# A change to a kernel

A Trainium2 kernel in raw Bass. Each change is traced through the code before it is run; then its result is given, and at the end why.

## The kernel

This version passes the check below. Parts that the changes do not touch are left out, as marked.

~~~python
from contextlib import ExitStack
import concourse.bass as bass
from concourse import mybir
P = 128
F32 = mybir.dt.float32
F32R = mybir.dt.float32r
ALU = mybir.AluOpType
ACT = mybir.ActivationFunctionType
AX = mybir.AxisListType
EPS = 1e-5
def flamingo_gated_block(
    nc: bass.Bass,
    x: bass.AP,
    ctx_in: bass.AP,
    g_xattn: bass.AP,
    g_ffn: bass.AP,
    Wq: bass.AP,
    bq: bass.AP,
    Wkv: bass.AP,
    bkv: bass.AP,
    Wo: bass.AP,
    bo: bass.AP,
# ... lines 23 to 29 left out
):
    B, L, D = x.shape
    M, C = ctx_in.shape[1:]
    ROUNDS, _, E = Wg.shape
    F = W1.shape[2]
    H = 16
    DH = D // H
    SCALE = float(DH) ** -0.5
    HQ = 32 // DH
    NQ = P // 32
    VW = DH + 2
    HS = 3
    PT = -(-H * M // P)
    N = B * L
    CH = 512
    NC = N // CH
    TC = CH // P
    NF = F // P
    BG = B // TC
    STEPS = ROUNDS * NC
    HM = HQ * M
    GATE_OPS = 11
    assert L == P and D == P and H == HQ * NQ and N % CH == 0 and F == NF * P and B % TC == 0
    tiles = [min(P, H * M - P * c) for c in range(PT)]
    head0 = [min(P * c // M, H - HS) for c in range(PT)]
    assert all((P * c + n - 1) // M < h + HS for c, (n, h) in enumerate(zip(tiles, head0)))
    TG = [(0, 4), (4, 8), (8, PT)]
    PVS = [(0, 3), (3, 6), (6, 8), (8, PT)]
    assert M <= P and C <= P and TC * M <= CH and F == CH and NF == 4 and STEPS == B
    with ExitStack() as stack:
        def sb(name, shape, dt=F32):
            return stack.enter_context(nc.sbuf_tensor(name, shape, dt))
        def sem(name):
            return stack.enter_context(nc.semaphore(name))
        ps = stack.enter_context(nc.psum_tensor("ps", [P, 8, CH], F32))
        ident = sb("ident", [P, P])
        head_at = sb("head_at", [P, NQ, HQ])
        head_mask = sb("head_mask", [P, HQ])
        before = sb("before", [P, E, E])
        after = sb("after", [P, E, E])
# ... lines 70 to 72 left out
        NCOL = E * NF + E + 2
# ... lines 74 to 102 left out
        xn = sb("xn", [P, B, D])
# ... lines 104 to 108 left out
        k_hi = sb("k_hi", [P, 2, HQ * M], F32R)
        k_lo = sb("k_lo", [P, 2, HQ * M], F32R)
        row_head = sb("row_head", [P, PT, H])
        v_st = sb("v_st", [P, 2, PT, HS * VW])
        shifted = sb("shifted", [P, NQ, HM])
        prob = sb("prob", [P, H * M])
        probT = sb("probT", [P, PT, L])
        mx = sb("mx", [P, H])
        rden = sb("rden", [P, H])
        o_n = sb("o_n", [P, D])
        oT_sb = sb("oT_sb", [P, L])
        cur = sb("cur", [P, N])
        xnT = cur
        lga = sb("lga", [P, TC, E])
        lg = sb("lg", [P, TC, E])
        beat_ge = sb("beat_ge", [P, TC, E, E])
        beat_gt = sb("beat_gt", [P, TC, E, E])
# ... lines 126 to 129 left out
        th = sb("th", [P, TC, E])
        wgt = sb("wgt", [P, TC, E])
        cw = sb("cw", [P, TC, E])
        out_sb = xn
        attention = ExitStack()
        def early(name, shape, dt=F32):
            return attention.enter_context(nc.sbuf_tensor(name, shape, dt))
        pick_f = early("pick_f", [M, H + 1, M])
        pick = early("pick", [M, (H + 1) * M], F32R)
        vaug = early("vaug", [M, B, H, VW])
        v_hi = early("v_hi", [M, B, H, VW], F32R)
        v_lo = early("v_lo", [M, B, H, VW], F32R)
        v_blk = early("v_blk", [P, PT, B, HS * VW])
        ctx_sb = early("ctx_sb", [M, B, C])
        ctxT = early("ctxT", [C, B * M])
        attention.close()
        contrib = sb("contrib", [P, 2, CH])
        cwb_sb = sb("cwb_sb", [P, 2, CH])
        x_lo = sb("x_lo", [P, CH], F32R)
# ... lines 149 to 163 left out
        cols_ready = sem("cols_ready")
        headmask_ready = sem("headmask_ready")
        tg_ready = sem("tg_ready")
        ones_ready = sem("ones_ready")
        bn_step = sem("bn_step")
        mv_ready = sem("mv_ready")
        veps_ready = sem("veps_ready")
# ... lines 171 to 177 left out
        v_stage = sem("v_stage")
        v_split = sem("v_split")
# ... lines 180 to 188 left out
        exp_done = sem("exp_done")
        pt_done = sem("pt_done")
        pt_moved = sem("pt_moved")
        pv_done = sem("pv_done")
        rden_done = sem("rden_done")
        on_done = sem("on_done")
        oT_done = sem("oT_done")
        oT_moved = sem("oT_moved")
        wo_done = sem("wo_done")
        x1_done = sem("x1_done")
        st_done = sem("st_done")
# ... lines 200 to 219 left out
        fin_done = sem("fin_done")
        SC = 0
        TB = 4
        OB = ps[:, 6, 0:H * VW]
        OT = ps[:, 7, 0:L]
        AO = ps[:, 7, L:L + D]
        YB = 4
        CWB = ps[:, 6, :]
        LG = ps[:, 7, 0:TC * ROUNDS * 2 * E]
        LG_N = ROUNDS * 2 * E
        WS = E * F // B
        J_W, J_CTX, J_K, J_V = 0, 1, 1 + BG, 1 + 2 * BG
        J_XN, J_Q = 1 + 3 * BG, 1 + 4 * BG
        J_VF = 1 + 5 * BG
        JOBS = J_VF + PT
        on_dve = [J_V <= j < J_XN or J_VF <= j for j in range(JOBS)]
        NG = len(TG)
        def moved(eng, j):
            n = sum(d == on_dve[j] for d in on_dve[:j + 1])
            eng.wait_ge(pre_dve if on_dve[j] else pre_act, n)
        def bank(j):
            return ps[:, j % 8, :]
        COLS = bank(J_CTX)[:, TC * M:TC * M + NCOL]
        x_v = x.rearrange("b l d -> l b d")
# ... lines 244 to 248 left out
        def _(sp):
            sp.dma_start(wq_in[:, :], Wq).then_inc(wproj_ld, 16)
            sp.dma_start(wk_in[:, :], kv_v[0].rearrange("h d c -> h d c")).then_inc(wproj_ld, 16)
            sp.dma_start(wv_in[:, :], kv_v[1].rearrange("h d c -> h d c")).then_inc(wproj_ld, 16)
            sp.dma_start(wo_in[:, :], Wo).then_inc(wproj_ld, 16)
            for c in range(BG):
                sp.dma_start(x_sb[:, TC * c:TC * c + TC, :],
                             x_v[:, TC * c:TC * c + TC, :]).then_inc(x_in[c], 16)
            sp.dma_start(wg_in[:, :, :], Wg.rearrange("r h e -> h r e")).then_inc(moe_ld, 16)
            sp.dma_start(w1_in[:, :].rearrange("h (e f) -> h e f", e=E),
                         W1.rearrange("e h f -> h e f")).then_inc(moe_ld, 16)
            sp.dma_start(w2_in[:, :].rearrange("p (e k h) -> p e k h", e=E, k=NF),
                         W2.rearrange("e (k p) h -> p e k h", p=P)).then_inc(moe_ld, 16)
            for c in range(NC):
                sp.wait_ge(fin_done, c + 1)
                sp.dma_start(out_v[:, TC * c:TC * c + TC, :],
                             out_sb[:, TC * c:TC * c + TC, :]).then_inc(out_st, 16)
            sp.wait_ge(out_st, 16 * NC)
        @block.gpsimd
        def _(pool):
# ... lines 269 to 296 left out
            def rstd_of(n):
                pool.wait_ge(mv_ready, B * n)
                nc.gpsimd.tensor_scalar(veps[:, :], mv[:, :, 1], EPS, None, ALU.add).then_inc(veps_ready, 1)
                pool.wait_ge(veps_ready, n)
                nc.gpsimd.tensor_tensor(rstd[:, :], veps[:, :], minus_half[:, :], ALU.pow).then_inc(rstd_ready, 1)
            rstd_of(1)
            headm = head_mask[:, :].unsqueeze(2).to_broadcast([P, HQ, M])
            def stage_k(b, s, first=False):
                if not first:
                    pool.wait_ge(scores_done, 2 * b - 2)
                pool.wait_ge(k_stage, 3 * b)
                kb = kT[:, bass.ds(b * M, M)].unsqueeze(1).to_broadcast([P, HQ, M])
                nc.gpsimd.tensor_tensor(k_f[:, :, :], kb, headm, ALU.mult).then_inc(k_stage, 1)
                nc.gpsimd.tensor_tensor(k_hi[:, s, :].rearrange("p (h m) -> p h m", m=M), kb, headm,
                                        ALU.mult).then_inc(k_stage, 1)
                pool.wait_ge(k_stage, 3 * b + 2)
                nc.gpsimd.tensor_tensor(k_lo[:, s, :], k_f[:, :, :].rearrange("p h m -> p (h m)"), k_hi[:, s, :].bitcast(F32),
                                        ALU.subtract).then_inc(k_stage, 1)
            def stage_v(b, s):
                pool.wait_ge(pv_done, NG * b)
                nc.gpsimd.tensor_copy(v_st[:, s, :, :], v_blk[:, :, bass.ds(b, 1), :]
                                      .rearrange("p c b v -> p c (b v)")).then_inc(v_stage, 1)
            def split_w(b):
                s = bass.ds(b * WS, WS)
                pool.wait_ge(w_hi, 2 * b + 2)
                nc.gpsimd.tensor_tensor(w1_lo[:, s], w1_in[:, s], w1_hi[:, s].bitcast(F32),
                                        ALU.subtract).then_inc(w_split, 1)
                nc.gpsimd.tensor_tensor(w2_lo[:, s], w2_in[:, s], w2_hi[:, s].bitcast(F32),
                                        ALU.subtract).then_inc(w_split, 1)
            pool.wait_ge(headmask_ready, 1)
            moved(pool, J_K + BG - 1)
            stage_k(0, 0, first=True)
# ... lines 329 to 331 left out
            nc.gpsimd.tensor_scalar(bo_row[:, :], bo_row[:, :], tgates[:, 0:1], None,
                                    ALU.mult).then_inc(xres_step, 1)
            pool.wait_ge(xres_step, 1)
            for c in range(BG):
                pool.wait_ge(x_in[c], 16)
            nc.gpsimd.tensor_tensor(xres[:, :, :], x_sb[:, :, :],
                                    bo_row[:, :].unsqueeze(1).to_broadcast([P, B, D]),
                                    ALU.add).then_inc(xres_step, 1)
            pool.wait_ge(moe_ld, 16 * 3)
            moved(pool, JOBS - 1)
            def stage(b, s, last=False):
                stage_v(b, s)
                split_w(b)
                if not last:
                    stage_k(b + 2, s)
# ... lines 347 to 354 left out
            UNITS = STEPS * E
# ... lines 356 to 363 left out
        def _(act):
# ... lines 365 to 408 left out
            def move_pt(b, g):
                first, end = TG[g]
                act.wait_ge(pt_done, NG * b + g + 1)
                act.wait_ge(pv_done, NG * b + g + 1)
                nc.scalar.activation(probT[:, first:end, :], ps[:, TB + g % 2, 0:(end - first) * L]
                                     .rearrange("p (c l) -> p c l", l=L), ACT.Copy).then_inc(pt_moved, 1)
            def move_oT(b):
                act.wait_ge(oT_done, b + 1)
                nc.scalar.activation(oT_sb[:, :], OT, ACT.Copy).then_inc(oT_moved, 1)
            def split_w(b):
                w = bass.ds(b * WS, WS)
                nc.scalar.activation(w1_hi[:, w], w1_in[:, w], ACT.Copy).then_inc(w_hi, 1)
                nc.scalar.activation(w2_hi[:, w], w2_in[:, w], ACT.Copy).then_inc(w_hi, 1)
            def exponentials(b, half, first=False):
                cols = slice(half * 2 * HM, (half + 1) * 2 * HM)
                act.wait_ge(sub_done, 2 * b + half + 1)
                if not first:
                    act.wait_ge(pt_done, NG * b)
                nc.scalar.activation(prob[:, cols], shifted[:, :, :].rearrange("p q n -> p (q n)")[:, cols],
                                     ACT.Exp, scale=SCALE).then_inc(exp_done, 1)
            def stage_q(b, s, first=False):
                if not first:
                    act.wait_ge(scores_done, 2 * b - 2)
                for q in range(NQ):
                    rows = slice(32 * q, 32 * q + 32)
                    t = nc.scalar.activation(q_hi[rows, s, q, :], qT[rows, bass.ds(b * L, L)], ACT.Copy)
                t.then_inc(q_hi_done, 1)
            def attend(b, s, first=False, scores=True, queries=True):
                if queries:
                    stage_q(b + 2, s)
                split_w(b)
                for g in range(NG):
                    move_pt(b, g)
                if not first:
                    move_oT(b - 1)
                if scores:
                    exponentials(b + 1, 0)
                    exponentials(b + 1, 1)
            moved(act, J_Q + BG - 1)
            act.wait_ge(q_zero, 2)
            stage_q(0, 0, first=True)
            stage_q(1, 1, first=True)
            act.wait_ge(moe_ld, 16 * 3)
            exponentials(0, 0, first=True)
            exponentials(0, 1, first=True)
            attend(0, 0, first=True)
            attend(1, 1)
            with act.Fori(1, B // 2 - 1) as j:
                attend(2 * j, 0)
                attend(2 * j + 1, 1)
            attend(B - 2, 0, queries=False)
            attend(B - 1, 1, scores=False, queries=False)
            move_oT(B - 1)
            for c in range(NC):
                act.wait_ge(curT_done, c + 1)
                nc.scalar.activation(cur[:, CH * c:CH * (c + 1)], ps[:, 4 + c, :], ACT.Copy).then_inc(cur_ready, TC)
            def gelu(n, e, k):
                act.wait_ge(w1_done, n + 1)
                act.wait_ge(lo_done, n + 1)
                nc.scalar.activation(g_sb[:, k, :], ps[:, k, :], ACT.Gelu_apprx_tanh,
                                     bias=b1_c[:, e * NF + k:e * NF + k + 1]).then_inc(gelu_done, 1)
            def high(n, u, e, k):
                act.wait_ge(gelu_done, n + NF + 1)
                act.wait_ge(y_done, u + 1)
                nc.scalar.activation(h_hi[:, e % 2, k, :], g_sb[:, k, :], ACT.Copy).then_inc(hi_act, 1)
            def hidden(u, e, gate=None):
                n = u * NF
                gelu(n, e, 0)
                gelu(n + 1, e, 1)
                high(n + 1, u, e, 1)
                if gate is not None:
                    act.wait_ge(gate_step, GATE_OPS * (gate + 1))
                    nc.scalar.activation(th[:, :, :], half_d[:, :, :], ACT.Tanh).then_inc(th_done, 1)
                gelu(n + 2, e, 2)
                gelu(n + 3, e, 3)
                high(n + 3, u, e, 3)
            def move_cwb(u, e):
                act.wait_ge(cwb_done, u + 1)
                act.wait_ge(y_read, u + 1)
                nc.scalar.activation(cwb_sb[:, e % 2, :], CWB, ACT.Copy).then_inc(cwb_moved, 1)
# ... lines 489 to 500 left out
        def _(dve):
            dve.sem_inc(lo_done, NF)
            dve.sem_inc(y_read, 2)
            nc.vector.memset(vaug[:, :, :, DH:VW], 1.0).then_inc(ones_ready, 1)
            nc.vector.memset(v_blk[:, PT - 1, :, :], 0.0).then_inc(ones_ready, 1)
            def aggregate():
                for b in range(B):
                    last = nc.vector.bn_aggr(mv[:, b, :], stats[:, b, :])
                    last.then_inc(mv_ready, 1)
            def normalise(src, n):
                dve.wait_ge(rstd_ready, n)
                for b in range(B):
                    nc.vector.tensor_scalar(xn[:, b, :], src[:, b, :], mv[:, b, 0:1], rstd[:, b:b + 1],
                                            ALU.subtract, ALU.mult).then_inc(xn_ready, 1)
            nc.vector.memset(q_hi[:, :, :, :].bitcast(F32), 0.0).then_inc(q_zero, 1)
            nc.vector.memset(q_lo[:, :, :, :].bitcast(F32), 0.0).then_inc(q_zero, 1)
            def stage_q(b, s):
                dve.wait_ge(q_hi_done, b + 1)
                for q in range(NQ):
                    rows = slice(32 * q, 32 * q + 32)
                    t = nc.vector.tensor_tensor(q_lo[rows, s, q, :], qT[rows, bass.ds(b * L, L)],
                                                q_hi[rows, s, q, :].bitcast(F32), ALU.subtract)
                t.then_inc(q_lo_done, 1)
# ... lines 524 to 530 left out
            nc.vector.tensor_reduce(head_mask[:, :], head_at[:, :, :].rearrange("p q h -> p h q"), AX.X,
                                    ALU.add).then_inc(headmask_ready, 1)
            dve.wait_ge(small_ld, 16 * 3)
            normalise(x_sb, 1)
            for c in range(BG):
                dve.wait_ge(pre_mm, J_V + c + 1)
                nc.vector.tensor_tensor(
                    vaug[:, TC * c:TC * (c + 1), :, 0:DH],
                    bank(J_V + c)[0:M, :].rearrange("m (b h d) -> m b h d", b=TC, h=H),
                    bv_row[0:M, :].rearrange("m (h d) -> m h d", h=H).unsqueeze(1).to_broadcast([M, TC, H, DH]),
                    ALU.add).then_inc(pre_dve, 1)
            dve.wait_ge(ones_ready, 2)
            dve.wait_ge(pre_dve, BG)
            nc.vector.tensor_copy(v_hi[:, :, :, :], vaug[:, :, :, :]).then_inc(v_split, 1)
            dve.wait_ge(v_split, 1)
            nc.vector.tensor_tensor(v_lo[:, :, :, :], vaug[:, :, :, :], v_hi[:, :, :, :].bitcast(F32),
                                    ALU.subtract).then_inc(v_split, 1)
            for c in range(PT):
                n, h = tiles[c], head0[c]
                dve.wait_ge(pre_mm, J_VF + c + 1)
                nc.vector.tensor_tensor(
                    v_blk[0:n, c, :, :].rearrange("p b (h v) -> p b h v", v=VW),
                    bank(J_VF + c)[0:n, 0:B * HS * VW].rearrange("p (b h v) -> p b h v", b=B, v=VW),
                    row_head[0:n, c, h:h + HS].unsqueeze(1).unsqueeze(3).to_broadcast([n, B, HS, VW]),
                    ALU.mult).then_inc(pre_dve, 1)
            moved(dve, J_Q + BG - 1)
            dve.wait_ge(q_zero, 2)
# ... lines 558 to 562 left out
            nc.vector.tensor_tensor(wg_s[:, :, 1, :], wg_in[:, :, :], wg_s[:, :, 0, :].bitcast(F32),
                                    ALU.subtract).then_inc(wg_split, 1)
            mx_v = mx[:, :].rearrange("p (q h) -> p q h", q=NQ)
            o_v = OB.rearrange("p (h v) -> p h v", v=VW)
            def shift(b, half, first=False):
                two = slice(2 * half, 2 * half + 2)
                scores = ps[:, SC + 2 * half:SC + 2 * half + 2, 0:HM].rearrange("p q (h m) -> p q h m", m=M)
                dve.wait_ge(scores_done, 2 * b + half + 1)
                nc.vector.tensor_reduce(mx_v[:, two, :], scores, AX.X, ALU.max).then_inc(mx_done, 1)
                dve.wait_ge(mx_done, 2 * b + half + 1)
                if not first:
                    dve.wait_ge(exp_done, 2 * b + half - 1)
                nc.vector.tensor_tensor(shifted[:, two, :].rearrange("p q (h m) -> p q h m", m=M), scores,
                                        mx_v[:, two, :].unsqueeze(3).to_broadcast([P, 2, HQ, M]),
                                        ALU.subtract).then_inc(sub_done, 1)
            def normalise_o(b):
                dve.wait_ge(pv_done, NG * b + 2 * NG)
                nc.vector.reciprocal(rden[:, :], o_v[:, :, DH]).then_inc(rden_done, 1)
                dve.wait_ge(rden_done, b + 1)
                nc.vector.tensor_tensor(o_n[:, :].rearrange("p (h d) -> p h d", h=H), o_v[:, :, 0:DH],
                                        rden[:, :].unsqueeze(2).to_broadcast([P, H, DH]),
                                        ALU.mult).then_inc(on_done, 1)
            def add_residual(b):
                row = bass.ds(b * D, D)
                dve.wait_ge(wo_done, b + 1)
                nc.vector.scalar_tensor_tensor(out=x1_sb[:, :, :].rearrange("p b d -> p (b d)")[:, row], in0=AO,
                                               scalar=tgates[:, 0:1],
                                               in1=xres[:, :, :].rearrange("p b d -> p (b d)")[:, row],
                                               op0=ALU.mult, op1=ALU.add).then_inc(x1_done, 1)
            def attend(b, s, scores=True, queries=True, values=True, residual=True):
                if scores:
                    shift(b + 1, 0)
                if values:
                    normalise_o(b - 1)
                if scores:
                    shift(b + 1, 1)
                if queries:
                    stage_q(b + 2, s)
                if residual:
                    add_residual(b - 2)
# ... lines 603 to 610 left out
                attend(2 * j + 1, 1)
            attend(B - 2, 0, queries=False)
            attend(B - 1, 1, scores=False, queries=False)
            attend(B, 0, scores=False, queries=False)
            add_residual(B - 1)
            dve.wait_ge(x1_done, B)
            for b in range(B):
                nc.vector.bn_stats(stats[:, b, :], x1_sb[:, b, :]).then_inc(bn_step, 1)
# ... lines 619 to 622 left out
            def split_x(i):
                cc = cur[:, bass.ds((i % NC) * CH, CH)]
                dve.wait_ge(cur_ready, TC * i + TC)
                dve.wait_ge(w1_done, E * NF * i)
                nc.vector.tensor_copy(x_hi[:, :], cc).then_inc(x_hi_done, 1)
                dve.wait_ge(x_hi_done, i + 1)
                nc.vector.tensor_tensor(x_lo[:, :], cc, x_hi[:, :].bitcast(F32), ALU.subtract).then_inc(x_split, 1)
            def lo(n, e, k):
                nc.vector.tensor_tensor(h_lo[:, e % 2, k, :], g_sb[:, k, :],
                                        h_hi[:, e % 2, k, :].bitcast(F32), ALU.subtract).then_inc(lo_done, 1)
            def split_hidden(u, e, pair):
                k = 2 * pair
                n = u * NF + k
                dve.wait_ge(gelu_done, n + NF + 1)
                dve.wait_ge(y_done, u + 1)
                nc.vector.tensor_copy(h_hi[:, e % 2, k, :], g_sb[:, k, :]).then_inc(hi_dve, 1)
                dve.wait_ge(hi_dve, 2 * u + pair + 1)
                lo(n, e, k)
                dve.wait_ge(hi_act, 2 * u + pair + 1)
                lo(n + 1, e, k + 1)
            def share(u, e):
                dve.wait_ge(y_done, u + 3)
                dve.wait_ge(cwb_moved, u + 2)
                dve.wait_ge(cur_ready, B + u - 1)
                nc.vector.scalar_tensor_tensor(out=contrib[:, e % 2, :], in0=ps[:, YB + e % 2, :],
                                               scalar=b2_c[:, e:e + 1], in1=cwb_sb[:, e % 2, :],
                                               op0=ALU.add, op1=ALU.mult).then_inc(y_read, 1)
            def router(i):
                t = [GATE_OPS * i]
                def step(ins):
                    t[0] = t[0] + 1
                    ins.then_inc(gate_step, 1)
                def settle():
                    dve.wait_ge(gate_step, t[0])
# ... lines 657 to 687 left out
            def weights(i):
                dve.wait_ge(th_done, i + 1)
                nc.vector.tensor_scalar(wgt[:, :, :], th[:, :, :], 0.5, 0.5, ALU.mult,
                                        ALU.add).then_inc(wgt_done, 1)
                dve.wait_ge(wgt_done, i + 1)
                dve.wait_ge(cwb_moved, E * i + 1)
                nc.vector.scalar_tensor_tensor(out=cw[:, :, :], in0=rank[:, :, :], scalar=2.0,
                                               in1=wgt[:, :, :], op0=ALU.is_lt, op1=ALU.mult).then_inc(cw_ready, 1)
            def unit(i, e, last=False):
                u = i * E + e
                if e == E - 1 and not last:
                    router(i + 1)
                if not (last and e == E - 1):
                    split_hidden(u + 1, (e + 1) % E, 0)
                    if e == E - 2 and not last:
                        split_x(i + 1)
                    split_hidden(u + 1, (e + 1) % E, 1)
                if e == E - 1 and not last:
                    weights(i + 1)
                share(u, e)
# ... lines 708 to 724 left out
        def _(pe):
# ... lines 726 to 766 left out
            for c in range(BG):
                j = J_Q + c
                moved(pe, j - 8)
                moved(pe, J_XN + c)
                mm(bank(j), wT[:, 0, :], xnT[:, CH * c:CH * (c + 1)], start=True, stop=True).then_inc(pre_mm, 1)
            pe.wait_ge(v_split, 2)
            pe.wait_ge(pick_ready, 1)
            for c in range(PT):
                j = J_VF + c
                n, h = tiles[c], slice(head0[c], head0[c] + HS)
                moved(pe, j - 8)
                for m, v in enumerate((v_hi, v_lo)):
                    t = mm(bank(j)[0:n, 0:B * HS * VW].rearrange("p (b x) -> p b x", b=B), pick[:, P * c:P * c + n],
                           v[:, :, h, :].rearrange("m b h v -> m b (h v)"), start=m == 0, stop=m == 1)
                t.then_inc(pre_mm, 1)
            def scores(b, s, q, first=False):
                if q == 0:
                    pe.wait_ge(q_lo_done, b + 1)
                    pe.wait_ge(k_stage, 3 * b + 3)
                if q % 2 == 0 and not first:
                    pe.wait_ge(sub_done, 2 * b - 1 + q // 2)
                passes = ((q_hi, k_hi), (q_hi, k_lo), (q_lo, k_hi))
                for n, (qs, ks) in enumerate(passes):
                    t = mm(ps[:, SC + q, 0:HM], qs[:, s, q, :], ks[:, s, :], start=n == 0, stop=n == len(passes) - 1)
                if q % 2 == 1:
                    t.then_inc(scores_done, 1)
            def transpose_probs(b, g):
                pe.wait_ge(exp_done, 2 * b + (1 if TG[g][1] * P <= 2 * HM else 2))
                pe.wait_ge(pt_moved, NG * b + NG + (1 if g == 2 else 0))
                for k, c in enumerate(range(*TG[g])):
                    t = tr(ps[0:tiles[c], TB + g % 2, k * L:(k + 1) * L], prob[:, P * c:P * c + tiles[c]], ident[:, :])
                t.then_inc(pt_done, 1)
            def weigh_values(b, s, first, end):
                if first == 0:
                    pe.wait_ge(v_stage, b + 1)
                    pe.wait_ge(on_done, b)
                for c in range(first, end):
                    for g, tg in enumerate(TG):
                        if c == tg[0]:
                            pe.wait_ge(pt_moved, NG * b + g + NG + 1)
                    n, h = tiles[c], head0[c]
                    t = mm(OB[:, h * VW:(h + HS) * VW], probT[0:n, c, :], v_st[0:n, s, c, :],
                           start=c == 0, stop=c == PT - 1, skip_group_check=True)
                    if any(c == tg[1] - 1 for tg in TG):
                        t.then_inc(pv_done, 1)
            def transpose_o(b, first=False):
                pe.wait_ge(on_done, b + 1)
                if not first:
                    pe.wait_ge(x1_done, b)
                tr(OT, o_n[:, :], ident[:, :]).then_inc(oT_done, 1)
            def project_o(b):
                pe.wait_ge(oT_moved, b + 1)
                mm(AO, oT_sb[:, :], wT[:, 3, :], start=True, stop=True).then_inc(wo_done, 1)
            def attend(b, s, logits=True, values=True, project=True, probs=True):
                for q in range(NQ):
                    if logits:
                        scores(b + 1, 1 - s, q)
                    if q == 1 and project:
                        project_o(b - 2)
                    if values:
                        weigh_values(b - 1, 1 - s, *PVS[q])
                if probs:
                    for g in range(NG):
                        transpose_probs(b, g)
                if values:
                    transpose_o(b - 1, first=not project)
            moved(pe, JOBS - 1)
            for q in range(NQ):
                scores(0, 0, q, first=True)
# ... lines 836 to 840 left out
            attend(B - 2, 0)
            attend(B - 1, 1, logits=False)
            attend(B, 0, logits=False, probs=False)
            project_o(B - 1)
            pe.wait_ge(x1_done, B)
            for b in range(B):
                pe.wait_ge(xn_ready, B + b + 1)
# ... lines 848 to 850 left out
            def logits(i):
                pe.wait_ge(x_split, i + 1)
                pe.wait_ge(gate_step, GATE_OPS * i)
                for t in range(TC):
                    o = LG[:, t * LG_N:(t + 1) * LG_N]
                    wg = wg_s[:, :, :, :].rearrange("p r s e -> p (r s e)")
                    mm(o, x_hi[:, t * P:(t + 1) * P], wg, start=True, stop=False)
                    m = mm(o, x_lo[:, t * P:(t + 1) * P], wg, start=False, stop=True)
                m.then_inc(logits_done, 1)
            def up(u, e):
                for k in range(NF):
                    n = u * NF + k
                    w = slice(e * F + k * P, e * F + (k + 1) * P)
                    pe.wait_ge(gelu_done, n + 1)
                    mm(ps[:, k, :], w1_hi[:, w], x_hi[:, :], start=True, stop=False)
                    mm(ps[:, k, :], w1_hi[:, w], x_lo[:, :], start=False, stop=False)
                    mm(ps[:, k, :], w1_lo[:, w], x_hi[:, :], start=False, stop=True).then_inc(w1_done, 1)
            def spread(u, i, e):
                if e == 0:
                    pe.wait_ge(cw_ready, i + 1)
                pe.wait_ge(cwb_moved, u + 1)
                for t in range(TC):
                    m = tr(CWB[:, t * P:(t + 1) * P], cw[:, t, e:e + 1].to_broadcast([P, P]), ident[:, :])
                m.then_inc(cwb_done, 1)
            def down(u, e):
                pe.wait_ge(y_read, u + 1)
                yb = ps[:, YB + e % 2, :]
                for k in range(NF):
                    w = slice((e * NF + k) * D, (e * NF + k + 1) * D)
                    pe.wait_ge(lo_done, u * NF + k + NF + 1)
                    hh, hl = h_hi[:, e % 2, k, :], h_lo[:, e % 2, k, :]
                    mm(yb, w2_hi[:, w], hh, start=k == 0, stop=False)
                    mm(yb, w2_hi[:, w], hl, start=False, stop=False)
                    m = mm(yb, w2_lo[:, w], hh, start=False, stop=k == NF - 1)
                m.then_inc(y_done, 1)
# ... lines 886 to 910 left out
_INS = ["x", "ctx_768", "g_xattn", "g_ffn", "L0_xattn_Wq", "L0_xattn_bq", "L0_xattn_Wkv", "L0_xattn_bkv",
        "L0_xattn_Wo", "L0_xattn_bo", "L0_ffn_Wg", "L0_ffn_bg", "L0_ffn_W1", "L0_ffn_b1", "L0_ffn_W2", "L0_ffn_b2"]
def kernel(**inputs):
# ... lines 914 to 919 left out
    for name in _INS:
        a = _np.ascontiguousarray(inputs[name])
        arrays[f"in_{name}_dram"] = a
        args.append(nc.dram_tensor(f"in_{name}_dram", a.shape, _mybir.dt.from_np(a.dtype), kind="ExternalInput").ap())
    x = inputs["x"]
    args.append(nc.dram_tensor("out_0_dram", x.shape, _mybir.dt.float32, kind="ExternalOutput").ap())
# ... lines 926 to 929 left out
~~~

## The check

Each version is built for the chip and then run in the instruction-level simulator with its race detector on. The run must end, and the outputs must be finite and agree with the reference within bounds. A version can fail by a data race, a semaphore race, a deadlock, NaN or inf, wrong values, a read of memory that it has not written, or a refusal by the build. The simulator fills memory that was never written with NaN and refuses most reads of bytes that still belong to an earlier tile.

## Change 1, to the kernel above

~~~diff
--- before.py
+++ after.py
@@ -37,9 +37,9 @@
     SCALE = float(DH) ** -0.5
     HQ = 32 // DH
     NQ = P // 32
-    VW = DH + 2
-    HS = 3
     PT = -(-H * M // P)
+    HS = 4
+    H2 = 2 * P // M
     N = B * L
     CH = 512
     NC = N // CH
@@ -51,8 +51,11 @@
     GATE_OPS = 11
     assert L == P and D == P and H == HQ * NQ and N % CH == 0 and F == NF * P and B % TC == 0
     tiles = [min(P, H * M - P * c) for c in range(PT)]
-    head0 = [min(P * c // M, H - HS) for c in range(PT)]
-    assert all((P * c + n - 1) // M < h + HS for c, (n, h) in enumerate(zip(tiles, head0)))
+    head0 = [H2 * (c // 2) + c % 2 for c in range(PT)]
+    heads = [min(HS, H - h) for h in head0]
+    assert PT % 2 == 0 and all(h <= P * c // M and (P * c + n - 1) // M < h + k
+                               for c, (n, h, k) in enumerate(zip(tiles, head0, heads)))
+    VS = 2 * P + H2 * DH
     TG = [(0, 4), (4, 8), (8, PT)]
     PVS = [(0, 3), (3, 6), (6, 8), (8, PT)]
     assert M <= P and C <= P and TC * M <= CH and F == CH and NF == 4 and STEPS == B
@@ -109,16 +112,30 @@
         k_hi = sb("k_hi", [P, 2, HQ * M], F32R)
         k_lo = sb("k_lo", [P, 2, HQ * M], F32R)
         row_head = sb("row_head", [P, PT, H])
-        v_st = sb("v_st", [P, 2, PT, HS * VW])
+        v_st = sb("v_st", [P, 2, (PT + 2) * P])
         shifted = sb("shifted", [P, NQ, HM])
         prob = sb("prob", [P, H * M])
         probT = sb("probT", [P, PT, L])
         mx = sb("mx", [P, H])
-        rden = sb("rden", [P, H])
-        o_n = sb("o_n", [P, D])
+        den = sb("den", [P, H])
+        rden = sb("rden", [P, D])
+        rT_sb = sb("rT_sb", [P, L])
         oT_sb = sb("oT_sb", [P, L])
         cur = sb("cur", [P, N])
         xnT = cur
+        out_sb = xn
+        attention = ExitStack()
+        def early(name, shape, dt=F32):
+            return attention.enter_context(nc.sbuf_tensor(name, shape, dt))
+        pick_f = early("pick_f", [M, H + 1, M])
+        pick = early("pick", [M, (H + 1) * M], F32R)
+        v_sb = early("v_sb", [M, B, H, DH])
+        v_hi = early("v_hi", [M, B, H, DH], F32R)
+        v_lo = early("v_lo", [M, B, H, DH], F32R)
+        v_blk = early("v_blk", [P, PT, B, HS * DH])
+        ctx_sb = early("ctx_sb", [M, B, C])
+        ctxT = early("ctxT", [C, B * M])
+        attention.close()
         lga = sb("lga", [P, TC, E])
         lg = sb("lg", [P, TC, E])
         beat_ge = sb("beat_ge", [P, TC, E, E])
@@ -130,19 +147,6 @@
         th = sb("th", [P, TC, E])
         wgt = sb("wgt", [P, TC, E])
         cw = sb("cw", [P, TC, E])
-        out_sb = xn
-        attention = ExitStack()
-        def early(name, shape, dt=F32):
-            return attention.enter_context(nc.sbuf_tensor(name, shape, dt))
-        pick_f = early("pick_f", [M, H + 1, M])
-        pick = early("pick", [M, (H + 1) * M], F32R)
-        vaug = early("vaug", [M, B, H, VW])
-        v_hi = early("v_hi", [M, B, H, VW], F32R)
-        v_lo = early("v_lo", [M, B, H, VW], F32R)
-        v_blk = early("v_blk", [P, PT, B, HS * VW])
-        ctx_sb = early("ctx_sb", [M, B, C])
-        ctxT = early("ctxT", [C, B * M])
-        attention.close()
         contrib = sb("contrib", [P, 2, CH])
         cwb_sb = sb("cwb_sb", [P, 2, CH])
         x_lo = sb("x_lo", [P, CH], F32R)
@@ -164,7 +168,7 @@
         cols_ready = sem("cols_ready")
         headmask_ready = sem("headmask_ready")
         tg_ready = sem("tg_ready")
-        ones_ready = sem("ones_ready")
+        fill_done = sem("fill_done")
         bn_step = sem("bn_step")
         mv_ready = sem("mv_ready")
         veps_ready = sem("veps_ready")
@@ -190,10 +194,11 @@
         pt_done = sem("pt_done")
         pt_moved = sem("pt_moved")
         pv_done = sem("pv_done")
+        den_done = sem("den_done")
         rden_done = sem("rden_done")
-        on_done = sem("on_done")
-        oT_done = sem("oT_done")
-        oT_moved = sem("oT_moved")
+        rT_done = sem("rT_done")
+        rT_moved = sem("rT_moved")
+        oT_ready = sem("oT_ready")
         wo_done = sem("wo_done")
         x1_done = sem("x1_done")
         st_done = sem("st_done")
@@ -220,8 +225,8 @@
         fin_done = sem("fin_done")
         SC = 0
         TB = 4
-        OB = ps[:, 6, 0:H * VW]
-        OT = ps[:, 7, 0:L]
+        OT = ps[:, 6, 0:L]
+        RT = ps[:, 7, 0:L]
         AO = ps[:, 7, L:L + D]
         YB = 4
         CWB = ps[:, 6, :]
@@ -237,6 +242,8 @@
         def moved(eng, j):
             n = sum(d == on_dve[j] for d in on_dve[:j + 1])
             eng.wait_ge(pre_dve if on_dve[j] else pre_act, n)
+        def slot(c):
+            return c % 2 * (PT // 2) + c // 2
         def bank(j):
             return ps[:, j % 8, :]
         COLS = bank(J_CTX)[:, TC * M:TC * M + NCOL]
@@ -314,8 +321,12 @@
                                         ALU.subtract).then_inc(k_stage, 1)
             def stage_v(b, s):
                 pool.wait_ge(pv_done, NG * b)
-                nc.gpsimd.tensor_copy(v_st[:, s, :, :], v_blk[:, :, bass.ds(b, 1), :]
-                                      .rearrange("p c b v -> p c (b v)")).then_inc(v_stage, 1)
+                for odd in range(2):
+                    at = odd * (P + DH)
+                    nc.gpsimd.tensor_copy(
+                        v_st[:, s, at:at + PT // 2 * VS].rearrange("p (c w) -> p c w", w=VS)[:, :, 0:HS * DH],
+                        v_blk[:, odd * (PT // 2):(odd + 1) * (PT // 2), bass.ds(b, 1), :]
+                        .rearrange("p c b v -> p c (b v)")).then_inc(v_stage, 1)
             def split_w(b):
                 s = bass.ds(b * WS, WS)
                 pool.wait_ge(w_hi, 2 * b + 2)
@@ -339,6 +350,7 @@
                                     ALU.add).then_inc(xres_step, 1)
             pool.wait_ge(moe_ld, 16 * 3)
             moved(pool, JOBS - 1)
+            pool.wait_ge(fill_done, 2)
             def stage(b, s, last=False):
                 stage_v(b, s)
                 split_w(b)
@@ -412,9 +424,10 @@
                 act.wait_ge(pv_done, NG * b + g + 1)
                 nc.scalar.activation(probT[:, first:end, :], ps[:, TB + g % 2, 0:(end - first) * L]
                                      .rearrange("p (c l) -> p c l", l=L), ACT.Copy).then_inc(pt_moved, 1)
-            def move_oT(b):
-                act.wait_ge(oT_done, b + 1)
-                nc.scalar.activation(oT_sb[:, :], OT, ACT.Copy).then_inc(oT_moved, 1)
+            def move_rT(b):
+                act.wait_ge(rT_done, b + 1)
+                act.wait_ge(oT_ready, b)
+                nc.scalar.activation(rT_sb[:, :], RT, ACT.Copy).then_inc(rT_moved, 1)
             def split_w(b):
                 w = bass.ds(b * WS, WS)
                 nc.scalar.activation(w1_hi[:, w], w1_in[:, w], ACT.Copy).then_inc(w_hi, 1)
@@ -424,6 +437,7 @@
                 act.wait_ge(sub_done, 2 * b + half + 1)
                 if not first:
                     act.wait_ge(pt_done, NG * b)
+                    act.wait_ge(den_done, b)
                 nc.scalar.activation(prob[:, cols], shifted[:, :, :].rearrange("p q n -> p (q n)")[:, cols],
                                      ACT.Exp, scale=SCALE).then_inc(exp_done, 1)
             def stage_q(b, s, first=False):
@@ -433,17 +447,16 @@
                     rows = slice(32 * q, 32 * q + 32)
                     t = nc.scalar.activation(q_hi[rows, s, q, :], qT[rows, bass.ds(b * L, L)], ACT.Copy)
                 t.then_inc(q_hi_done, 1)
-            def attend(b, s, first=False, scores=True, queries=True):
+            def attend(b, s, scores=True, queries=True):
                 if queries:
                     stage_q(b + 2, s)
                 split_w(b)
                 for g in range(NG):
                     move_pt(b, g)
-                if not first:
-                    move_oT(b - 1)
                 if scores:
                     exponentials(b + 1, 0)
                     exponentials(b + 1, 1)
+                move_rT(b)
             moved(act, J_Q + BG - 1)
             act.wait_ge(q_zero, 2)
             stage_q(0, 0, first=True)
@@ -451,14 +464,13 @@
             act.wait_ge(moe_ld, 16 * 3)
             exponentials(0, 0, first=True)
             exponentials(0, 1, first=True)
-            attend(0, 0, first=True)
+            attend(0, 0)
             attend(1, 1)
             with act.Fori(1, B // 2 - 1) as j:
                 attend(2 * j, 0)
                 attend(2 * j + 1, 1)
             attend(B - 2, 0, queries=False)
             attend(B - 1, 1, scores=False, queries=False)
-            move_oT(B - 1)
             for c in range(NC):
                 act.wait_ge(curT_done, c + 1)
                 nc.scalar.activation(cur[:, CH * c:CH * (c + 1)], ps[:, 4 + c, :], ACT.Copy).then_inc(cur_ready, TC)
@@ -501,8 +513,8 @@
         def _(dve):
             dve.sem_inc(lo_done, NF)
             dve.sem_inc(y_read, 2)
-            nc.vector.memset(vaug[:, :, :, DH:VW], 1.0).then_inc(ones_ready, 1)
-            nc.vector.memset(v_blk[:, PT - 1, :, :], 0.0).then_inc(ones_ready, 1)
+            nc.vector.memset(v_blk[:, PT - 1, :, :], 0.0).then_inc(fill_done, 1)
+            nc.vector.memset(v_st[:, :, :], 0.0).then_inc(fill_done, 1)
             def aggregate():
                 for b in range(B):
                     last = nc.vector.bn_aggr(mv[:, b, :], stats[:, b, :])
@@ -535,23 +547,23 @@
             for c in range(BG):
                 dve.wait_ge(pre_mm, J_V + c + 1)
                 nc.vector.tensor_tensor(
-                    vaug[:, TC * c:TC * (c + 1), :, 0:DH],
+                    v_sb[:, TC * c:TC * (c + 1), :, :],
                     bank(J_V + c)[0:M, :].rearrange("m (b h d) -> m b h d", b=TC, h=H),
                     bv_row[0:M, :].rearrange("m (h d) -> m h d", h=H).unsqueeze(1).to_broadcast([M, TC, H, DH]),
                     ALU.add).then_inc(pre_dve, 1)
-            dve.wait_ge(ones_ready, 2)
             dve.wait_ge(pre_dve, BG)
-            nc.vector.tensor_copy(v_hi[:, :, :, :], vaug[:, :, :, :]).then_inc(v_split, 1)
+            nc.vector.tensor_copy(v_hi[:, :, :, :], v_sb[:, :, :, :]).then_inc(v_split, 1)
             dve.wait_ge(v_split, 1)
-            nc.vector.tensor_tensor(v_lo[:, :, :, :], vaug[:, :, :, :], v_hi[:, :, :, :].bitcast(F32),
+            nc.vector.tensor_tensor(v_lo[:, :, :, :], v_sb[:, :, :, :], v_hi[:, :, :, :].bitcast(F32),
                                     ALU.subtract).then_inc(v_split, 1)
+            dve.wait_ge(fill_done, 1)
             for c in range(PT):
-                n, h = tiles[c], head0[c]
+                n, h, k = tiles[c], head0[c], heads[c]
                 dve.wait_ge(pre_mm, J_VF + c + 1)
                 nc.vector.tensor_tensor(
-                    v_blk[0:n, c, :, :].rearrange("p b (h v) -> p b h v", v=VW),
-                    bank(J_VF + c)[0:n, 0:B * HS * VW].rearrange("p (b h v) -> p b h v", b=B, v=VW),
-                    row_head[0:n, c, h:h + HS].unsqueeze(1).unsqueeze(3).to_broadcast([n, B, HS, VW]),
+                    v_blk[0:n, slot(c), :, 0:k * DH].rearrange("p b (h v) -> p b h v", v=DH),
+                    bank(J_VF + c)[0:n, 0:B * k * DH].rearrange("p (b h v) -> p b h v", b=B, v=DH),
+                    row_head[0:n, c, h:h + k].unsqueeze(1).unsqueeze(3).to_broadcast([n, B, k, DH]),
                     ALU.mult).then_inc(pre_dve, 1)
             moved(dve, J_Q + BG - 1)
             dve.wait_ge(q_zero, 2)
@@ -563,7 +575,6 @@
             nc.vector.tensor_tensor(wg_s[:, :, 1, :], wg_in[:, :, :], wg_s[:, :, 0, :].bitcast(F32),
                                     ALU.subtract).then_inc(wg_split, 1)
             mx_v = mx[:, :].rearrange("p (q h) -> p q h", q=NQ)
-            o_v = OB.rearrange("p (h v) -> p h v", v=VW)
             def shift(b, half, first=False):
                 two = slice(2 * half, 2 * half + 2)
                 scores = ps[:, SC + 2 * half:SC + 2 * half + 2, 0:HM].rearrange("p q (h m) -> p q h m", m=M)
@@ -575,13 +586,19 @@
                 nc.vector.tensor_tensor(shifted[:, two, :].rearrange("p q (h m) -> p q h m", m=M), scores,
                                         mx_v[:, two, :].unsqueeze(3).to_broadcast([P, 2, HQ, M]),
                                         ALU.subtract).then_inc(sub_done, 1)
+            def denominators(b):
+                dve.wait_ge(exp_done, 2 * b + 2)
+                nc.vector.tensor_reduce(den[:, :], prob[:, :].rearrange("p (h m) -> p h m", m=M), AX.X,
+                                        ALU.add).then_inc(den_done, 1)
+                dve.wait_ge(den_done, b + 1)
+                dve.wait_ge(rT_done, b)
+                nc.vector.reciprocal(rden[:, :].rearrange("p (h d) -> p h d", h=H),
+                                     den[:, :].unsqueeze(2).to_broadcast([P, H, DH])).then_inc(rden_done, 1)
             def normalise_o(b):
                 dve.wait_ge(pv_done, NG * b + 2 * NG)
-                nc.vector.reciprocal(rden[:, :], o_v[:, :, DH]).then_inc(rden_done, 1)
-                dve.wait_ge(rden_done, b + 1)
-                nc.vector.tensor_tensor(o_n[:, :].rearrange("p (h d) -> p h d", h=H), o_v[:, :, 0:DH],
-                                        rden[:, :].unsqueeze(2).to_broadcast([P, H, DH]),
-                                        ALU.mult).then_inc(on_done, 1)
+                dve.wait_ge(rT_moved, b + 1)
+                dve.wait_ge(wo_done, b)
+                nc.vector.tensor_tensor(oT_sb[:, :], OT, rT_sb[:, :], ALU.mult).then_inc(oT_ready, 1)
             def add_residual(b):
                 row = bass.ds(b * D, D)
                 dve.wait_ge(wo_done, b + 1)
@@ -589,13 +606,15 @@
                                                scalar=tgates[:, 0:1],
                                                in1=xres[:, :, :].rearrange("p b d -> p (b d)")[:, row],
                                                op0=ALU.mult, op1=ALU.add).then_inc(x1_done, 1)
-            def attend(b, s, scores=True, queries=True, values=True, residual=True):
+            def attend(b, s, scores=True, queries=True, values=True, residual=True, sums=True):
                 if scores:
                     shift(b + 1, 0)
+                if sums:
+                    denominators(b)
+                if scores:
+                    shift(b + 1, 1)
                 if values:
                     normalise_o(b - 1)
-                if scores:
-                    shift(b + 1, 1)
                 if queries:
                     stage_q(b + 2, s)
                 if residual:
@@ -611,7 +630,7 @@
                 attend(2 * j + 1, 1)
             attend(B - 2, 0, queries=False)
             attend(B - 1, 1, scores=False, queries=False)
-            attend(B, 0, scores=False, queries=False)
+            attend(B, 0, scores=False, queries=False, sums=False)
             add_residual(B - 1)
             dve.wait_ge(x1_done, B)
             for b in range(B):
@@ -773,10 +792,10 @@
             pe.wait_ge(pick_ready, 1)
             for c in range(PT):
                 j = J_VF + c
-                n, h = tiles[c], slice(head0[c], head0[c] + HS)
+                n, h = tiles[c], slice(head0[c], head0[c] + heads[c])
                 moved(pe, j - 8)
                 for m, v in enumerate((v_hi, v_lo)):
-                    t = mm(bank(j)[0:n, 0:B * HS * VW].rearrange("p (b x) -> p b x", b=B), pick[:, P * c:P * c + n],
+                    t = mm(bank(j)[0:n, 0:B * heads[c] * DH].rearrange("p (b x) -> p b x", b=B), pick[:, P * c:P * c + n],
                            v[:, :, h, :].rearrange("m b h v -> m b (h v)"), start=m == 0, stop=m == 1)
                 t.then_inc(pre_mm, 1)
             def scores(b, s, q, first=False):
@@ -798,38 +817,38 @@
                 t.then_inc(pt_done, 1)
             def weigh_values(b, s, first, end):
                 if first == 0:
-                    pe.wait_ge(v_stage, b + 1)
-                    pe.wait_ge(on_done, b)
+                    pe.wait_ge(v_stage, 2 * b + 2)
+                    pe.wait_ge(oT_ready, b)
                 for c in range(first, end):
                     for g, tg in enumerate(TG):
                         if c == tg[0]:
                             pe.wait_ge(pt_moved, NG * b + g + NG + 1)
-                    n, h = tiles[c], head0[c]
-                    t = mm(OB[:, h * VW:(h + HS) * VW], probT[0:n, c, :], v_st[0:n, s, c, :],
-                           start=c == 0, stop=c == PT - 1, skip_group_check=True)
+                    n = tiles[c]
+                    t = mm(OT, v_st[0:n, s, c * P:(c + 1) * P], probT[0:n, c, :], start=c == 0, stop=c == PT - 1)
                     if any(c == tg[1] - 1 for tg in TG):
                         t.then_inc(pv_done, 1)
-            def transpose_o(b, first=False):
-                pe.wait_ge(on_done, b + 1)
+            def transpose_rden(b, first=False):
+                pe.wait_ge(rden_done, b + 1)
                 if not first:
-                    pe.wait_ge(x1_done, b)
-                tr(OT, o_n[:, :], ident[:, :]).then_inc(oT_done, 1)
-            def project_o(b):
-                pe.wait_ge(oT_moved, b + 1)
+                    pe.wait_ge(x1_done, b - 1)
+                    pe.wait_ge(rT_moved, b)
+                tr(RT, rden[:, :], ident[:, :]).then_inc(rT_done, 1)
+            def project_o(b, last=False):
+                pe.wait_ge(oT_ready, b + 1)
+                pe.wait_ge(rT_moved, b + (1 if last else 2))
                 mm(AO, oT_sb[:, :], wT[:, 3, :], start=True, stop=True).then_inc(wo_done, 1)
             def attend(b, s, logits=True, values=True, project=True, probs=True):
                 for q in range(NQ):
                     if logits:
                         scores(b + 1, 1 - s, q)
-                    if q == 1 and project:
+                    if q == 2 and project:
                         project_o(b - 2)
                     if values:
                         weigh_values(b - 1, 1 - s, *PVS[q])
                 if probs:
                     for g in range(NG):
                         transpose_probs(b, g)
-                if values:
-                    transpose_o(b - 1, first=not project)
+                    transpose_rden(b, first=not project)
             moved(pe, JOBS - 1)
             for q in range(NQ):
                 scores(0, 0, q, first=True)
@@ -841,7 +860,7 @@
             attend(B - 2, 0)
             attend(B - 1, 1, logits=False)
             attend(B, 0, logits=False, probs=False)
-            project_o(B - 1)
+            project_o(B - 1, last=True)
             pe.wait_ge(x1_done, B)
             for b in range(B):
                 pe.wait_ge(xn_ready, B + b + 1)
~~~

### Trace

**1. Hunks in order.**
- Constants: `VW` goes, `HS = 4`, `H2`, new `head0`/`heads`, `VS`.
- SBUF: `v_st` becomes [P, 2, (PT+2)*P]; `den`, wide `rden` and `rT_sb` are new; `o_n` goes; the `early` block now overlays the router tiles too.
- Semaphores: `fill_done`, `den_done`, `rT_done`, `rT_moved`, `oT_ready` replace `ones_ready`, `on_done`, `oT_done`, `oT_moved`.
- PSUM: `OT` is in bank 6; `RT` and `AO` share bank 7.
- Pool: `stage_v` makes two strided copies and waits `fill_done`.
- ACT: `move_rT(b)` sits at the end of `attend(b)`; `exponentials` waits `den_done`.
- DVE: memsets, `v_sb`, `slot(c)`, `denominators`, a new `normalise_o`, and a new order in `attend`.
- PE: the value product has swapped operands, `transpose_rden`, and `project_o` at q == 2 with new waits.

**2. Do the value windows line up?** Shapes are not printed. The asserts and `TG` put PT in 9..12; M = 77 is a fitting trial, giving PT = 10, H2 = 3, VS = 280. `head0` = 0,1,3,4,6,7,9,10,12,13, and `heads` is 4 except 3 for c = 9. The assert at c = 7 has 1023//77 = 13 < 14, and at c = 9 has 1231//77 = 15 < 16. Chunk c = 2i starts at 256i + 24i = 280i. Chunk c = 2i+1 starts at 136 + 280i. The odd view ends at 136 + 1400 = 1536 = (PT+2)*P. Chunk 8 ends at column 128 of its window. Chunk 9 spills 8 columns past window 9, which no matmul reads. The layout holds.

**3. Are all bytes of `v_st` and `v_blk` written?** `slot(9)` = 9 = PT-1, the slot set by the first memset, so rows 80..127 and columns 24..31 are zero. The other slots are filled on all 128 rows. `v_st` is zeroed, and Pool waits `fill_done` 2 before the stages. PE waits `v_stage` 2b+2, which covers both copies. `fill_done` 1 can only be met by the first memset, since VectorE is FIFO. Closed.

**4. Does the wider overlay harm?** The router tiles shown (`lga`, `lg`, `beat_ge`, `cw`) are used after attention. The last reader of `v_blk`, `stage_v(B-1)`, leads through `v_stage`, `pv_done` and `oT_ready` to the DVE tail. Several allocations and part of the router are left out, so a space total cannot be formed.

**5. SBUF reuse in the new chain.** `prob`: `exponentials(b+1)` waits `den_done` b+1, after `denominators(b)` has read it. `rden`: the reciprocal waits `rT_done` b, after the transpose of b-1. `rT_sb`: `move_rT(b)` waits `oT_ready` b. `oT_sb`: `normalise_o(b)` waits `wo_done` b. Each has its line. `normalise_o` takes one PSUM input and one from SBUF, which is legal for VectorE.

**6. Can the new order deadlock?** Middle trip, b = 4. DVE runs `shift(5,0)`, `denominators(4)` needing exp_done 10, `shift(5,1)` needing exp_done 10, then `normalise_o(3)`. ACT `exponentials(5,0)` needs `den_done` 5, which the second of those gives. `normalise_o(3)` needs `rT_moved` 4 and `wo_done` 3. PE `project_o(2)` needs `oT_ready` 3 and `rT_moved` 4, both from trip 3's work. `transpose_rden(4)` needs `x1_done` 3, which is `add_residual(2)`, reached after `normalise_o(3)`; the weights' product for b = 3 is already issued before it. No cycle.

**7. Bank 7, first trips.** `transpose_rden(1, first=not project)`: the calls for 0 and 1 are left out, but `project_o(-1)` cannot exist, so `first` is likely true at b = 1. Then no `rT_moved` wait protects `move_rT(0)`. Is RT overwritten under that read? `transpose_probs(1, 2)` waits `pt_moved` NG+NG+1. With the offset of NG implied by `weigh_values`, that count is `move_pt(1,0)`. ACT issues it after `move_rT(0)`, and ScalarE is strict FIFO. Ordered.

**8. Bank 7, middle trip.** PE order is project(b-2), transpose(b), project(b-1), transpose(b+1). project(b-2) waits `rT_moved` b, so ACT has finished RT(b-1). transpose(b) waits `x1_done` b-1, so DVE has finished AO(b-2). project(b-1) therefore follows the residual read of b-2 because transpose(b) stood before it on PE. So the protection of AO against the next projection comes only from the wait in `transpose_rden`.

**9. Bank 7, last trip.** `attend(B, ..., probs=False)` now skips `transpose_rden` altogether, since the call moved under `if probs`. The last one is `transpose_rden(B-1)`, which waits `x1_done` B-2, meaning `add_residual(B-3)`. PE then runs in `attend(B)`: `project_o(B-2)` at q == 2 and the remaining products of B-1, and after it `project_o(B-1, last=True)`. What holds that back until `add_residual(B-2)` has read AO?
- `pe.wait_ge(oT_ready, b + 1)` is `oT_ready` B, from `normalise_o(B-1)`.
- `pe.wait_ge(rT_moved, b + 1)` is `rT_moved` B, from `move_rT(B-1)`, whose own waits are `rT_done` B and `oT_ready` B-1.

DVE's `attend(B, ..., sums=False)` runs `normalise_o(B-1)` first and then `add_residual(B-2)`. The increment met by PE comes from the instruction before the residual read, not after it. Between them the only other PE waits are `v_stage`, `oT_ready` B-1, `pt_moved` and the `rT_moved` B of `project_o(B-2)`, none after the residual. The next `x1_done` wait stands after `project_o(B-1)`.

Before the change, `transpose_o(B-1)` waited `x1_done` B-1 and `project_o(B-1)` followed through `oT_moved`, so this edge existed and was removed.

**10. Is it a real overlap?** On completion of `normalise_o(B-1)`, PE is released to write `AO = ps[:, 7, L:L + D]`, while VectorE proceeds to `scalar_tensor_tensor(... in0=AO ...)` for B-2. Its `wo_done` B-1 was already required by `normalise_o(B-1)`. Both touch the same bytes, and the Trainium skill's PSUM page says a TensorE write with a VectorE access on one bank and quadrant is a collision the hardware does not arbitrate.

**11. Bank 6.** `weigh_values(b)` waits `oT_ready` b, so `OT` was read by `normalise_o(b-1)`. `pv_done` orders the read after the last product. Closed.

**12. Weighing.** The arithmetic, the padding and the steady loop hold. The one fault is the unordered pair `project_o(B-1)` write against `add_residual(B-2)` read of AO, present on every schedule. Wrong values could follow from it, but the race detector meets the missing order itself. The forecast is a data race in PSUM bank 7 at the end of attention.

Verdict before the run: it fails with a data race (chance of passing: 4 in 100).

### Result

The version failed with a data race.

~~~text
PsumBankConflict: PSUM bank conflict (core 0): PE WRITE(ps) and the earlier DVE READ(ps) both use PSUM bank 7, partitions 0-31, and nothing orders them: the earlier instruction is DVE instruction #262 and engine PE is only synchronized with DVE instructions through #261.
Prior Instruction I-1301 : DVE TensorScalarPtr wait:S[wo_done]>=15 out=[dt.float32@x_sb_set+1792:[[2048, 128], [1, 128]]] in=[dt.float32@ps_set+3712:[[4096, 128], [1, 128]], dt.float32@tgates_set:[[2, 128], [1, 1]], dt.float32@xres_set+1792:[[2048, 128], [1, 128]]] op0=AluOpType.mult reverse0=False op1=AluOpType.add reverse1=False apply_transpose=False is_tensor_scalar_addr=False is_scalar_tensor_tensor=True is_tensor_tensor_scan=False negate_second_output=False  update:S[x1_done]++1
Current Instruction I-2229 :  PE Matmult wait:S[rT_moved]>=16 out=[dt.float32@ps_set+3712:[[4096, 128], [1, 128]]] in=[dt.float32@wT_set+384:[[512, 128], [1, 128]], dt.float32@oT_sb_set:[[128, 128], [1, 128]]] start_tensor_calc=True stop_tensor_calc=True tile_size=(128, 128) tile_position=(0, 0)  update:S[wo_done]++1
~~~

## Trying a fix

Step 9 found it. The DVE `TensorScalarPtr` waiting `wo_done>=15` is `add_residual(B-2)`, batch 14 by its offset 1792; the PE matmul waiting `rT_moved>=16` is `project_o(B-1, last=True)`. The repair must supply `x1_done` B-1 before that matmul.

~~~diff
--- before.py
+++ after.py
@@ -837,4 +837,6 @@
                 pe.wait_ge(oT_ready, b + 1)
                 pe.wait_ge(rT_moved, b + (1 if last else 2))
+                if last:
+                    pe.wait_ge(x1_done, b)
                 mm(AO, oT_sb[:, :], wT[:, 3, :], start=True, stop=True).then_inc(wo_done, 1)
             def attend(b, s, logits=True, values=True, project=True, probs=True):
~~~

With b = B-1 the new wait asks for 15 increments of `x1_done`, which `add_residual(B-2)` completes. That instruction needs only `wo_done` 15 from the already issued `project_o(B-2)`, so no cycle arises. Earlier projections stay behind the wait in `transpose_rden`. The patch adds no storage. What remains is a second fault in the left-out lines, in the wider overlay or in the space total, that the first one hid. Chance of passing: 86 in 100.

The patched version passed the check.

The pass confirms that the one wait orders the residual read of B-2 before the last projection, in the simulator; a chip was not tried. It cures the fault, adds no other order and gives up only the overlap of those two. The forecast's "needs only `wo_done` 15" is too narrow: on DVE the read also follows `normalise_o(B-1)`, with its `pv_done` and `rT_moved` waits. `project_o(B-1)` already waits for that instruction, so no cycle follows.

## Why change 1 failed

The deciding rule, from the race detector's message and the Trainium skill's PSUM page alike, is that accesses by two engines to one bank and quadrant must be ordered. Before the change, `transpose_o(B-1)` waited for `x1_done` B - 1, and `project_o(B-1)` followed it through `oT_moved`. The page says the hardware does not arbitrate, so a chip would be exposed to a collision or a wrong residual (not run).

The trace in hindsight. The forecast of a data race was right. Step 9 decided it, by asking which increment follows the residual read once `probs=False` drops the transpose; steps 8 and 10 hold as well. Step 1 places the wait on `fill_done` in `stage_v`, but it stands before the stages, as step 3 says. Step 2 rested on a trial M = 77, and step 7 on left-out PE calls for the first trips. The patched version's pass, with this one wait added, also answers in the check the doubts about layout, unwritten bytes, space and deadlock in steps 2 to 7.

To carry over. When the call of a helper that holds a wait moves under a condition that is false on the last trip, check that trip separately: for each PSUM bank and quadrant rewritten there, find a wait, direct or through other engines, that rests on an increment made by the other engine's previous access or by a later compute instruction or drain of that engine, not merely on one from shortly before that access.
